# A change to a kernel

A Trainium2 kernel in raw Bass for eight cores. Each change is traced through the code before it is run; then its result is given, and at the end why.

## The inputs

From the reference program:

~~~python
kernel_name = 'mk_seq_preln_d1_jaxref_1024_a17713'
def setup_inputs(seed: int = 0):
    np.random.seed(seed)
    _w = jnp.asarray
    def _L0_attn_setup():
        import jax, jax.numpy as jnp
        import numpy as np
        import math
        N_HEADS = 16
        def _rope_tables(seq_len, head_dim):
            pos = jnp.arange(seq_len, dtype=jnp.float32)
            freqs = jnp.exp(jnp.arange(0, head_dim, 2, dtype=jnp.float32) * (-math.log(10000.0) / head_dim))
            angles = pos[:, None] * freqs[None, :]
            cos_emb = jnp.zeros((seq_len, head_dim), jnp.float32).at[:, 0::2].set(jnp.cos(angles))
            sin_emb = jnp.zeros((seq_len, head_dim), jnp.float32).at[:, 1::2].set(jnp.sin(angles))
            return (cos_emb, sin_emb)
        key = jax.random.key(seed)
        ks = jax.random.split(key, 5)
        B, S, D = (2, 2048, 1024)
        scale = 1.0 / math.sqrt(D)
        return {'x': jax.random.normal(ks[0], (B, S, D), jnp.float32), 'Wq': jax.random.normal(ks[1], (D, D), jnp.float32) * scale, 'Wk': jax.random.normal(ks[2], (D, D), jnp.float32) * scale, 'Wv': jax.random.normal(ks[3], (D, D), jnp.float32) * scale, 'Wo': jax.random.normal(ks[4], (D, D), jnp.float32) * scale}
    _L0_attn_in = _L0_attn_setup()
    def _L0_ffn_setup():
        import jax, jax.numpy as jnp
        import numpy as np
        EPS = 1e-05
        def rmsnorm(x):
            return x * jax.lax.rsqrt(jnp.mean(x * x, axis=-1, keepdims=True) + EPS)
        def act_quant(x):
            scale = 127.0 / jnp.clip(jnp.max(jnp.abs(x), axis=-1, keepdims=True), 1e-05)
            q = jnp.clip(jnp.round(x * scale), -128.0, 127.0) / scale
            return x + jax.lax.stop_gradient(q - x)
        def weight_quant(w):
            scale = 1.0 / jnp.clip(jnp.mean(jnp.abs(w)), 1e-05)
            q = jnp.clip(jnp.round(w * scale), -1.0, 1.0) / scale
            return w + jax.lax.stop_gradient(q - w)
        def bitlinear(x, w, b):
            xq = act_quant(rmsnorm(x))
            wq = weight_quant(w)
            return jnp.einsum('bsd,fd->bsf', xq, wq) + b
        key = jax.random.key(seed)
        k0, k1, k2 = jax.random.split(key, 3)
        B, S, D, F = (2, 8192, 1024, 4096)
        x = jax.random.normal(k0, (B, S, D), dtype=jnp.float32)
        w1 = jax.random.normal(k1, (F, D), dtype=jnp.float32) * (1.0 / np.sqrt(D))
        b1 = jnp.zeros((F,), dtype=jnp.float32)
        w2 = jax.random.normal(k2, (D, F), dtype=jnp.float32) * (1.0 / np.sqrt(F))
        b2 = jnp.zeros((D,), dtype=jnp.float32)
        return {'x': x, 'w1': w1, 'b1': b1, 'w2': w2, 'b2': b2}
    _L0_ffn_in = _L0_ffn_setup()
    _d = {
        "L0_attn_x": _L0_attn_in["x"],
        "L0_attn_Wq": _L0_attn_in["Wq"],
        "L0_attn_Wk": _L0_attn_in["Wk"],
        "L0_attn_Wv": _L0_attn_in["Wv"],
        "L0_attn_Wo": _L0_attn_in["Wo"],
        "L0_ffn_w1": _L0_ffn_in["w1"],
        "L0_ffn_b1": _L0_ffn_in["b1"],
        "L0_ffn_w2": _L0_ffn_in["w2"],
        "L0_ffn_b2": _L0_ffn_in["b2"],
    }
    _x0 = _d["L0_attn_x"]
    _d["L0_attn_x"] = jax.random.normal(jax.random.fold_in(jax.random.key(seed), 1), (4, 4096, 1024), dtype=_x0.dtype)
    del _x0
    return _d
~~~

## The kernel

This version passes the check below. Parts that the changes do not touch are left out, as marked.

~~~python
import math
from contextlib import ExitStack
import numpy as np
import concourse.bass as bass
import concourse.mybir as mybir
from concourse.bass_utils import run_bass_kernel_spmd
F32 = mybir.dt.float32
BF16 = mybir.dt.bfloat16
F16 = mybir.dt.float16
F8 = mybir.dt.float8e4
AF = mybir.ActivationFunctionType
ALU = mybir.AluOpType
AX = mybir.AxisListType.X
B, S, D, FF = 4, 4096, 1024, 4096
TQ = S // 2
NDC = D // 128
NP = 8
NTB = S // 512
NQB = TQ // 512
NKT = S // 128
NBLK = NQB * NP
NIT = NBLK * NKT
NTT = TQ // 128
EPS = 1e-5
RND = 1536.0
SCALE = 0.125
NE = 6
NKC = 9
# ... lines 29 to 40 stand in the diff
        self.slot_step = {}
# ... lines 42 to 47 stand in the diff
        self.rows_out(NTT - 1)
    def share(self, step):
        return RATE + {1: SHIFT, 2: -SHIFT}.get(step % (NKT // 2), 0.0)
    def new_slot(self, kind, t, i, n, cost):
        self.slot[(kind, t, i)] = len(self.slot)
        if self.step < NSTEP:
            for _ in range(n):
                if self.free > 0:
                    self.free -= 1
                    self.burst[self.step] += 1
                    continue
                while self.credit <= 0:
                    self.step += 1
                    self.credit += self.share(self.step)
                if self.step >= NSTEP:
                    return
                self.ops[self.step] += 1
                self.credit -= cost
            self.slot_step[(kind, t, i)] = self.step
# ... lines 67 to 72 stand in the diff
    def rows_out(self, t):
        for hf in range(2):
            self.new_slot("f2", t, hf, 32, 1.0)
    def rows_in(self, t, lo, hi):
        for fc in range(lo, hi):
            self.new_slot("f1", t, fc, 8, 1.0)
    def wo(self, t):
        for hf in range(2):
            self.new_slot("wo", t, hf, 8, 1.0)
    def one_block(self, fb):
        self.not_before((fb + 1) * STEPS + WO_STEP)
        t0 = 4 * fb
        self.wo(t0)
        self.ln[(fb, 0)] = self.step + 2
        if fb == NQB - 1:
            return self.last_block()
        for t in range(t0 + 1, t0 + 4):
            self.wo(t)
        self.ln[(fb, 1)] = self.step + 1
# ... lines 92 to 103 stand in the diff
        self.new_slot("t1", t0, 0, 8, TR_COST)
        for t in range(t0 + 1, NTT):
            self.wo(t)
# ... lines 107 to 115 left out
PLAN = Plan()
def build_nc():
    nc = bass.Bass("TRN2", target_bir_lowering=False)
    def din(name, shape):
        return nc.dram_tensor(name, shape, F32, kind="ExternalInput").ap()
    x_tm = din("x_tm", [S, D])
    wqE = din("wqE", [D, 512])
    wkE = din("wkE", [D, 512])
    wvT = din("wvT", [D, D])
    woT = din("woT", [D, D])
    w1T = din("w1T", [D, FF])
    w2T = din("w2T", [FF, D])
    b1r = din("b1r", [1, FF])
    b2r = din("b2r", [1, D])
# ... lines 130 to 132 left out
    hblk = din("hblk", [128, 128])
    y_out = nc.dram_tensor("y", [TQ, D], F32, kind="ExternalOutput").ap()
    kscr = nc.dram_tensor("kscr", [16, 2, 32, S], BF16).ap()
# ... lines 136 to 141 stand in the diff
            return stack.enter_context(nc.sbuf_tensor(name, shape, dtype))
        SEMS = [
            "sBAR", "dEYF", "dEYB", "dEYE", "dWk", "dWq", "dWv0", "dWv1", "dCS0",
            "dCS1", "dCS2", "dWOS",
            "dXa0", "dXa1", "dXa2", "dXa3", "dXa4", "dXa5", "dXa6", "dXa7",
            "dA0", "dA1", "dA2", "dA3", "aW1", "vST", "aR", "vZ", "gZ", "pZT", "aZT", "pKQ", "vKR",
            "aKS", "pN", "vN", "pV", "aVE", "dKS0", "dKS1", "dKS2", "dKS3", "dKS4",
# ... lines 149 to 156 stand in the diff
        SM = {n: st_all.enter_context(nc.semaphore(n)) for n in SEMS}
        eye_f = mk(st_all, "eye_f", [128, 128])
        eye_b = mk(st_all, "eye_b", [128, 128], BF16)
        eye_h = mk(st_all, "eye_h", [128, 128], F16)
        ones_f = mk(st_all, "ones_f", [128, 128])
        ones_b = mk(st_all, "ones_b", [128, 32], BF16)
        negG = mk(st_all, "negG", [128, NP])
# ... lines 164 to 189 left out
        Vp = [mk(st_all, "Vp0", [128, NKT, 128], BF16)]
# ... lines 191 to 238 left out
        def kv_pair(e, b, sem):
            qb, m = divmod(b, NP)
            e.dma_start(out=Kp[b % 2][:],
                        in_=kscr[2 * m:2 * m + 2].rearrange(
                            "h a f s -> (h a f) s")).then_inc(sem, 16)
            e.dma_start(out=Qp[b % 2][:],
                        in_=qscr[2 * m:2 * m + 2, :, :,
                                 qb * 512:(qb + 1) * 512].rearrange(
                            "h a f s -> (h a f) s")).then_inc(sem, 16)
        @block.sync
        def _(e):
            def load_rot(lo, hi, sem):
                e.dma_start(out=cos_s[:, lo:hi], in_=cosT[:, lo:hi]
                            ).then_inc(sem, 16)
                e.dma_start(out=sin_s[:, lo:hi], in_=sinT[:, lo:hi]
                            ).then_inc(sem, 16)
# ... lines 255 to 264 left out
            def store_v(tb, m, sem):
                e.dma_start(out=vscr[m, :, 4 * tb:4 * tb + 4, :],
                            in_=vst[tb % NVS][:, m, :, :]).then_inc(sem, 16)
# ... lines 268 to 304 left out
            for m in range(4, NP):
                store_v(NTB - 1, m, VSEM[1])
            e.wait_ge(VSEM[1], 16 * (NP * 2 + NP - 1))
        @block.gpsimd
        def _(e):
            def load_w(src, dst, sem):
                for hf in range(2):
                    e.dma_start(
                        out=dst[:, 4 * hf:4 * hf + 4, :],
                        in_=src[hf * 512:(hf + 1) * 512, :].rearrange(
                            "(c p) f -> p c f", p=128)).then_inc(sem, 16)
# ... lines 316 to 319 left out
            for hf in range(2):
                e.dma_start(
                    out=wv_b[:, :, hf * 512:(hf + 1) * 512],
                    in_=wvT[:, hf * 512:(hf + 1) * 512].rearrange(
                        "(c p) f -> p c f", p=128)
# ... lines 325 to 330 stand in the diff
                e.tensor_scalar(zb[t % 2][:], xs[t % 8][:],
                                mv[t % 4][:, 0:1], rs[t % 4][:, 0:1],
                                ALU.subtract, ALU.mult
# ... lines 334 to 337 left out
            for i in range(NVS):
                e.wait_ge(VSEM[i], 16 * NP * len(range(i, NTB - 1, NVS)))
            e.dma_start(out=Vp[0][:, 0:NKT - 4, :],
                        in_=vscr[0, :, 0:NKT - 4, :]).then_inc(SM["dP1"], 16)
        @block.vector
        def _(e):
# ... lines 344 to 348 left out
            e.memset(nrnd[:], -RND)
# ... lines 350 to 379 left out
            def normmax(n):
                tb, kind, i = KQ[n]
                dst = knm if kind == "k" else qnm
# ... lines 383 to 437 left out
        def _(e):
# ... lines 439 to 465 left out
            def evac_v(v):
                tb, i, hf = v_unit(v)
                e.wait_ge(SM["pV"], v + 1)
                if v % 8 == 0 and tb >= NVS:
                    e.wait_ge(VSEM[tb % NVS], 16 * NP * (tb // NVS))
# ... lines 471 to 547 left out
        def _(e):
# ... lines 549 to 566 left out
            def proj_kq(n):
# ... lines 568 to 573 left out
                for c in range(NDC):
                    mm = e.matmul(bank(n % 2), w[:, c, i * 128:(i + 1) * 128],
# ... lines 576 to 578 left out
                mm.then_inc(SM["pKQ"], 1)
            def proj_v(v):
# ... lines 581 to 587 left out
                for c in range(NDC):
                    mm = e.matmul(bank(2 + v % 2),
# ... lines 590 to 593 left out
                mm.then_inc(SM["pV"], 1)
# ... lines 595 to 656 left out
        w1q = mk(st_all, "w1q", [128, NDC, FF], F8)
        w2q = mk(st_all, "w2q", [128, 32, D], F8)
# ... lines 659 to 668 stand in the diff
        b2b = mk(st_all, "b2b", [128, D])
        Dn = mk(st_all, "Dn", [128, 512])
        Cn = mk(st_all, "Cn", [128, 512])
        Tn = mk(st_all, "Tn", [128, 512])
        wgt = mk(st_all, "wgt", [128, 1024], BF16)
        w2sum = mk(st_all, "w2sum", [128, 32])
# ... lines 675 to 679 left out
        s1c = mk(st_all, "s1c", [128, 4])
        k1c = mk(st_all, "k1c", [128, 4])
# ... lines 682 to 687 left out
        mx1 = mk(st_all, "mx1", [128, 1])
        rr = mk(st_all, "rr", [128, 1])
# ... lines 690 to 698 stand in the diff
        def cV(b):
            return bank(6 if b < NP and b % 2 else 4)
        def cD(b):
            return bank(7 if b < NP and b % 2 else 5)
        SLOT = PLAN.slot
        K0 = SLOT[("wo", NTT - 4, 0)]
        TAIL_BANKS = [6 + K0 % 2, 6 + (K0 + 1) % 2, 0, 1, 2, 3, 4, 5]
        TAIL = range(NTT - 4, NTT)
        DONE = {}
        n_act = 0
        for (kind, t, i), k in SLOT.items():
            if kind == "t2" and t in TAIL:
# ... lines 711 to 715 left out
        qe = [Et[i].ap().bitcast(F16) for i in (4, 5)]
        def spare(t):
            return t in TAIL and t % 2 == 1
        def hs(t, lo, n):
# ... lines 720 to 735 stand in the diff
        def _(e):
            def load_kvq(b):
                if b >= 2:
                    e.wait_ge(SM["pSC"], NKT * (b - 1))
                kv_pair(e, b, DK[b % 2])
                if b >= 2:
                    e.wait_ge(SM["pAV"], NKT * (b - 1))
                e.dma_start(out=Vp[b % 2][:], in_=vscr[b % NP]
# ... lines 744 to 753 stand in the diff
                            ).then_inc(SM["dWO"], 16)
# ... lines 755 to 774 stand in the diff
                                    ).then_inc(SM["dB"], 16)
                if p == STEPS - 1:
                    load_wo(0)
                if p == PLAN.ln[(p // STEPS - 1, 0)] if p >= STEPS else False:
                    flip1(4 * (p // STEPS - 1))
                for t in range(LATE):
                    if p == PLAN.gelu[t] and t % 4 < 3:
# ... lines 782 to 812 stand in the diff
                    e.dma_start(out=y1[t % NY][:],
                                in_=x_tm[t * 128:(t + 1) * 128, :]
                                ).then_inc(YL[t % NY], 16)
            def store_y(t):
                e.wait_ge(SM["vOUT"], t + 1)
# ... lines 818 to 823 stand in the diff
                e.tensor_tensor(y1[t % NY][:], y1[t % NY][:], b2b[:], ALU.add
                                ).then_inc(SM["gB2"], 1)
# ... lines 826 to 830 left out
            for i in range(NY):
                e.wait_ge(YS[i], 16 * len(range(i, NTT, NY)))
        @block.tensor
        def _(e):
            def score(it):
                b, j = divmod(it, NKT)
# ... lines 837 to 850 left out
            def values(it):
# ... lines 852 to 857 left out
                if j == 0:
                    if b >= 2:
                        e.wait_ge(SM["vEV"], b - 1 if b <= NP else b)
                    if b == 4:
                        e.wait_ge(SM["vW2s"], 2)
# ... lines 863 to 871 left out
            def sums(it):
                b, j = divmod(it, NKT)
                for r in range(4):
                    E = Et[(it + r % 2) % NE]
                    mm = e.matmul(cD(b)[32 * r:32 * r + 32, :], ones_b[:],
# ... lines 877 to 880 left out
                    if r >= 2:
                        mm.then_inc(SM["pAV"], 1)
# ... lines 883 to 887 left out
            def side():
                for fb in range(NQB):
                    e.wait_ge(SM["vCTX"], NP * (fb + 1))
                    e.wait_ge(SM["dWO"], 16 * (fb + 1))
                    for w in range(4):
                        t = 4 * fb + w
                        yield from heads(t)
                        if t == LATE:
                            yield from turn1(t)
                    if fb == NQB - 1:
                        break
                    for t in range(4 * fb, 4 * fb + 4):
# ... lines 900 to 903 left out
                for t in TAIL:
                    yield from ffn1(t, 0, 4)
                    if t > LATE:
# ... lines 907 to 912 left out
                yield from turn2(NTT - 1)
                for hf in range(2):
# ... lines 915 to 937 stand in the diff
                        if m == NP - 1:
                            mm.then_inc(SM["pX"], 1)
                        yield
            def turn1(t):
                k = SLOT[("t1", t, 0)]
                e.wait_ge(SM["vQ1"], t + 1)
                wait_slot(k)
# ... lines 945 to 951 stand in the diff
            def ffn1(t, lo, hi):
                if t >= LATE:
# ... lines 954 to 965 stand in the diff
                            mm.then_inc(SM["pX"], 1)
                        yield
# ... lines 968 to 974 stand in the diff
                            xbank(k).bitcast(F16)[:, c * 128:(c + 1) * 128],
                            q2row(t, q)[:, c * 128:(c + 1) * 128], eye_h[:])
                        if c == 7:
                            mm.then_inc(SM["pX"], 1)
                        yield
            def ffn2(t, hf):
                if hf == 0:
# ... lines 982 to 994 stand in the diff
                        mm.then_inc(SM["pX"], 1)
                    yield
            units = side()
            score(0)
            for p in range(NSTEP):
                s = p % (NKT // 2)
                if p < STEPS:
# ... lines 1002 to 1006 left out
                if p > STEPS:
                    score(2 * p)
                if p != STEPS:
# ... lines 1010 to 1020 left out
                if p == 58:
                    e.wait_ge(SM["vW2s"], 1)
                    e.wait_ge(SM["vEV"], 3)
                    e.matmul(bank(4)[:, 0:1], ones_f[:], w2s1[:], start=True,
                             stop=True, skip_group_check=True
                             ).then_inc(SM["pW2s"], 1)
# ... lines 1027 to 1032 left out
        def _(e):
            def ln_chain(fb, part):
                w = slice(1, 4) if part else slice(0, 1)
                e.wait_ge(SM["vLN"], 2 * fb + part + 1)
# ... lines 1037 to 1041 left out
            def gelu(t):
                for hf in range(2):
                    e.wait_ge(*DONE[SLOT[("f1", t, 4 * hf + 3)]])
# ... lines 1045 to 1053 left out
            for it in range(NIT):
                p = it // 2
                m = (it // NKT) % NP
                if p >= STEPS and it % 2 == 0:
# ... lines 1058 to 1060 left out
                    for t in range(NTT - 4):
                        if p == PLAN.gelu[t]:
                            gelu(t)
                        if p == PLAN.rms[t]:
# ... lines 1065 to 1073 left out
            for t in TAIL:
                gelu(t)
                for q in range(4):
                    e.drain()
                    e.activation(Et[q][:], hs(t, q * 1024, 1024),
                                 AF.Square, accum_out=ss4[:, q:q + 1])
                e.drain().then_inc(SM["aSQ"], 1)
                rms_chain(t)
                for q in range(4):
                    k = SLOT[("t2", t, q)]
# ... lines 1084 to 1090 stand in the diff
                                 ).then_inc(SM["aX"], 1)
        @block.vector
        def _(e):
            def ctx_copy(b):
                e.wait_ge(SM["pAV"], NKT * (b + 1))
# ... lines 1096 to 1104 left out
                e.tensor_tensor(Dn[:], Dn[:], Tn[:], ALU.add)
                e.drain()
            def ctx_recip(hf):
# ... lines 1108 to 1120 stand in the diff
                        e.drain()
                        e.reduce_sum(w2s1[:], w2sum[:], axis=AX
                                     ).then_inc(SM["vW2s"], 1)
                    return
                if g < 64:
                    c, q = divmod(g - 32, 4)
                    dst = w1q[:, c, q * 1024:(q + 1) * 1024]
                    th, nth = thr1, nthr1
                else:
# ... lines 1130 to 1139 stand in the diff
                e.wait_ge(SM["pW2s"], 1)
                e.tensor_scalar(a2m[:], bank(4)[:, 0:1], 1.0 / (D * FF), 1e-5,
                                ALU.mult, ALU.max)
                e.drain().then_inc(SM["vW2s"], 1)
                e.tensor_scalar(a2q[:], a2m[:], 1.0 / 127.0, None, ALU.mult)
                e.tensor_scalar(thr2[:], a2m[:], 0.5, None, ALU.mult)
                e.tensor_scalar(nthr2[:], a2m[:], -0.5, None, ALU.mult)
                e.drain()
            def ln_stats(t, w):
                yt = y1[t % NY]
# ... lines 1150 to 1152 left out
                e.reduce_max(mxn[:, w, 0:1], yt[:], axis=AX)
                e.tensor_reduce(mxn[:, w, 1:2], yt[:], AX, ALU.min)
                e.drain()
                e.bn_aggr(lnmv[:, w, :], bs2[:])
            def ln_scales(fb, part):
# ... lines 1158 to 1165 left out
                e.wait_ge(SM["aLN"], 2 * fb + part + 1)
                e.drain()
                e.tensor_tensor(tA[:, w], tA[:, w], r2[:, w], ALU.mult)
# ... lines 1169 to 1172 left out
                e.tensor_scalar(c1o[:, w], tA[:, w], a1q[:, 0:1], None,
                                ALU.mult)
                e.drain()
                e.scalar_tensor_tensor(s1c[:, w], r2[:, w], 127.0, tB[:, w],
                                       ALU.mult, ALU.mult)
                e.drain()
                e.tensor_tensor(tA[:, w], lnmv[:, w, 0], s1c[:, w], ALU.mult)
                e.drain()
                e.tensor_scalar(k1c[:, w], tA[:, w], -1.0, RND, ALU.mult,
                                ALU.add)
                e.drain()
# ... lines 1184 to 1205 stand in the diff
                e.reduce_max(hm[:, hf:hf + 1], hs(t, hf * 2048, 2048), axis=AX,
                             apply_absolute_value=True)
            def h_sums(t):
                if t in TAIL:
                    e.wait_ge(SM["aSQ"], t - TAIL[0] + 1)
                e.drain()
                e.reduce_sum(s2a[:], ss4[:], axis=AX).then_inc(SM["vSS"], 1)
                e.reduce_max(mx1[:], hm[:], axis=AX)
            def h_scales(t):
                e.wait_ge(SM["aRR"], t + 1)
                e.drain()
                e.tensor_scalar(am2[:], mx1[:], rr[:, 0:1], 1e-5, ALU.mult,
                                ALU.max)
                e.drain()
                e.tensor_scalar(c2o[t % 2][:], am2[:], a2q[:, 0:1], None,
                                ALU.mult)
                e.reciprocal(am2[:], am2[:])
                e.drain()
                e.scalar_tensor_tensor(s2c[:], rr[:], 127.0, am2[:], ALU.mult,
                                       ALU.mult)
# ... lines 1226 to 1242 stand in the diff
                    yh = y1[t % NY][:, i * 512:(i + 1) * 512]
                    if i == 0:
                        e.wait_ge(YL[t % NY], 16 * (t // NY + 1))
                    e.wait_ge(SM["pX"], k + 1)
                    e.tensor_tensor(yh, xbank(k), yh, ALU.add
# ... lines 1248 to 1253 left out
                elif kind == "t1":
                    e.wait_ge(SM["pX"], k + 1)
                    e.tensor_scalar(
                        q1f[:], xbank(k).bitcast(F16).rearrange(
                            "p (c q) -> p c q", q=128), RND, None,
                        ALU.subtract).then_inc(SM["vX"], 1)
                elif kind == "f1":
                    e.wait_ge(SM["pX"], k + 1)
                    e.scalar_tensor_tensor(
# ... lines 1263 to 1265 left out
                        ALU.add).then_inc(SM["vX"], 1)
# ... lines 1267 to 1278 left out
            def ffn2_out(t, hf):
                k = SLOT[("f2", t, hf)]
                yh = y1[t % NY][:, hf * 512:(hf + 1) * 512]
                if hf == 0:
                    e.wait_ge(SM["gB2"], t + 1)
                e.wait_ge(SM["pX"], k + 1)
                e.scalar_tensor_tensor(yh, xbank(k), c2o[t % 2][:, 0:1], yh,
                                       ALU.mult, ALU.add
# ... lines 1287 to 1290 left out
            for p in range(NIT // 2):
                qb, ls = divmod(p, STEPS)
                s = p % (NKT // 2)
                if p >= NKT // 2:
                    b = p // (NKT // 2) - 1
                    if s == 1:
# ... lines 1297 to 1306 stand in the diff
                        w2_scale()
                    continue
                if p == STEPS:
                    e.wait_ge(SM["dB"], 32)
                for u, step in PLAN.slot_step.items():
                    if step == p:
                        evac(*u)
# ... lines 1314 to 1323 stand in the diff
                        quant_rows(t)
                    if p == PLAN.rms[t] + 2:
# ... lines 1326 to 1331 left out
            for u in SLOT:
                if u in PLAN.slot_step:
# ... lines 1334 to 1357 left out
def kernel(L0_attn_x, L0_attn_Wq, L0_attn_Wk, L0_attn_Wv, L0_attn_Wo,
# ... lines 1359 to 1380 left out
    def own_first(a, qh, axis):
        lo, hi = np.split(a, 2, axis=axis)
        pair = (hi, lo) if qh else (lo, hi)
        return np.ascontiguousarray(np.concatenate(pair, axis=axis))
# ... lines 1385 to 1403 left out
~~~

## The check

Each version is built for the chip and then run in the instruction-level simulator with its race detector on. The run must end, and the outputs must be finite and agree with the reference within bounds. A version can fail by a data race, a semaphore race, a deadlock, NaN or inf, wrong values, a read of memory that it has not written, or a refusal by the build. The simulator fills memory that was never written with NaN and refuses most reads of bytes that still belong to an earlier tile.

## Change 1, to the kernel above

~~~diff
--- before.py
+++ after.py
@@ -29,12 +29,15 @@
 NVS = 3
 NY = 5
 STEPS = NP * NKT // 2
-RATE = 5.0
+RATE = 4.0
 SHIFT = 3.6
 TR_COST = 0.4
 WO_STEP = 5
-BURST = 26
+BURST = 28
 NSTEP = NQB * STEPS
+NCH = 96
+NEARLY = 80
+LATE_STEP = STEPS + 14
 class Plan:
     def __init__(self):
         self.slot = {}
@@ -42,6 +45,7 @@
         self.ops = [0] * NSTEP
         self.burst = [0] * NSTEP
         self.ln, self.gelu, self.rms = {}, {}, {}
+        self.stat = {}
         self.step, self.credit, self.free = STEPS, 0.0, 0
         for fb in range(NQB):
             self.one_block(fb)
@@ -67,6 +71,8 @@
     def not_before(self, step):
         if self.step < step:
             self.step, self.credit = step, self.share(step)
+    def after_copy(self, step):
+        return step + 1 if step % (NKT // 2) == 0 else step
     def turn(self, t):
         for k in range(4):
             self.new_slot("t2", t, k, 8, TR_COST)
@@ -92,12 +98,14 @@
         for t in range(t0, t0 + 4):
             self.rows_in(t, 0, 8)
             g = self.step + 1
-            self.gelu[t], self.rms[t] = g, g + 6
+            s0 = self.after_copy(g + 1)
+            s1 = self.after_copy(s0 + 1)
+            self.gelu[t], self.stat[t], self.rms[t] = g, (s0, s1), s1 + 4
             self.not_before(g)
             if t:
                 self.free = BURST
                 self.rows_out(t - 1)
-            self.not_before(g + 10)
+            self.not_before(s1 + 8)
         assert self.rms[t0 + 3] + 3 < (fb + 2) * STEPS, self.rms
     def last_block(self):
         t0 = NTT - 4
@@ -136,6 +144,8 @@
     qscr = nc.dram_tensor("qscr", [16, 2, 32, TQ], BF16).ap()
     vscr = nc.dram_tensor("vscr", [NP, 128, NKT, 128], BF16).ap()
     woscr = nc.dram_tensor("woscr", [D, D], BF16).ap()
+    q1scr = nc.dram_tensor("q1scr", [128, 4, 256], BF16).ap()
+    q2scr = nc.dram_tensor("q2scr", [2, 128, 4, 512], BF16).ap()
     st_all = ExitStack()
     with st_all:
         def mk(stack, name, shape, dtype=F32):
@@ -149,8 +159,8 @@
             "dKS5", "dKS6", "dKS7", "dKS8", "dKS9",
             "dVS0", "dVS1", "dVS2", "dVS7", "dV7", "dP0", "dP1", "dHB", "vG", "pG", "aG",
             "dK0", "dK1", "dV0", "dV1", "pSC", "aEX", "pAV", "vEV", "vCTX",
-            "dB", "dWs0", "dWs1", "dWs2", "dWs3", "vWq", "vW2s", "pW2s",
-            "dWO", "dT1", "dT2a", "dT2b", "dXr0", "dXr1", "dXr2", "dXr3", "dXr4", "dXr5",
+            "dB", "dWs0", "dWs1", "dWs2", "dWs3", "dWx0", "dWx1", "vWq", "vW2s", "pW2s",
+            "dWO", "dT1s", "dT1", "dT2s", "dT2", "dXr0", "dXr1", "dXr2", "dXr3", "dXr4", "dXr5",
             "pX", "vX", "aX", "aSQ", "vLN", "aLN", "vQ1", "gB2", "aGE", "vSS", "aRR",
             "vQ2", "vOUT", "dY0", "dY1", "dY2", "dY3", "dY4", "dY5",
         ]
@@ -325,6 +335,8 @@
                 ).then_inc(SM["dWv0" if hf == 0 else "dWv1"], 16)
             e.dma_start(out=eye_h[:], in_=eyef).then_inc(SM["dEYE"], 16)
             for t in range(4, NKT):
+                if t == 16:
+                    e.dma_start(out=woscr, in_=woT).then_inc(SM["dWOS"], 16)
                 e.wait_ge(SM["aR"], t + 1)
                 if t >= 2:
                     e.wait_ge(SM["pZT"], t - 1)
@@ -659,10 +671,11 @@
         Vp.append(mk(st_all, "Vp1", [128, NKT, 128], BF16))
         Et = [mk(st_all, f"Et{i}", [128, 1024], BF16) for i in range(NE)]
         h = mk(st_all, "h", [128, FF])
-        q1s = mk(st_all, "q1s", [128, D], F16)
-        q1f = mk(st_all, "q1f", [128, NDC, 128], BF16)
-        q2s = [mk(st_all, f"q2s{i}", [128, 1024], F16) for i in range(2)]
-        q2f = mk(st_all, "q2f", [128, 32, 128], BF16)
+        qs = mk(st_all, "qs", [128, 1024], F16)
+        q1t = mk(st_all, "q1t", [128, 1024], BF16)
+        q1f = mk(st_all, "q1f", [128, 1024], BF16)
+        q2t = mk(st_all, "q2t", [128, 2048], BF16)
+        q2f = mk(st_all, "q2f", [128, 4096], BF16)
         y1 = [mk(st_all, f"y1_{i}", [128, D]) for i in range(NY)]
         ctx = mk(st_all, "ctx", [128, NP, 512], BF16)
         b1b = mk(st_all, "b1b", [128, FF])
@@ -690,9 +703,16 @@
         am2 = mk(st_all, "am2", [128, 1])
         s2c = mk(st_all, "s2c", [128, 1])
         c2o = [mk(st_all, f"c2o{i}", [128, 1]) for i in range(2)]
+        wx = [mk(st_all, "wx", [128, 1024]), y1[NY - 1]]
         wst = [h[:, i * 1024:(i + 1) * 1024] for i in range(4)]
         wo_v = h.ap().bitcast(BF16)
         WSEM = [SM[f"dWs{i}"] for i in range(4)]
+        XWSEM = [SM[f"dWx{i}"] for i in range(2)]
+        def chunk_home(g):
+            if g < NEARLY:
+                return wst[g % 4], WSEM[g % 4], 16 * (g // 4 + 1)
+            i = g - NEARLY
+            return wx[i % 2][:], XWSEM[i % 2], 16 * (i // 2 + 1)
         YL = [SM[f"dXr{i}"] for i in range(NY)]
         YS = [SM[f"dY{i}"] for i in range(NY)]
         Sp = [PS[:, 0:1024], PS[:, 1024:2048]]
@@ -720,16 +740,25 @@
             if spare(t):
                 return hk[lo // 2048][:, lo % 2048:lo % 2048 + n]
             return h[:, lo:lo + n]
+        LATE = TAIL[0]
+        qsb = qs.ap().bitcast(BF16)
+        q1r = q1t.ap().bitcast(F16)
+        q2r = q2t.ap().bitcast(F16)
         def q2row(t, q):
-            if t in TAIL and q >= 2:
+            if q >= 2:
                 return qe[q - 2]
-            return q2s[q % 2][:]
-        def q2t(t):
-            return Vp[0] if spare(t) else q2f
-        q1b = q1s.ap().bitcast(BF16)
-        q2b = [x.ap().bitcast(BF16) for x in q2s]
-        DT2 = [SM["dT2a"], SM["dT2b"]]
-        LATE = TAIL[0]
+            return q2r[:, q * 1024:(q + 1) * 1024]
+        def q1rows(t, c, r):
+            if t >= LATE:
+                return q1f[:, c * 128:(c + 1) * 128]
+            return q1f[:, r * 256 + c * 32:r * 256 + c * 32 + 32]
+        def q2wide(t):
+            return Vp[0][:] if spare(t) else q2f[:].rearrange(
+                "p (c q) -> p c q", q=128)
+        def q2rows(t, c, r):
+            if t >= LATE:
+                return q2wide(t)[:, c, :]
+            return q2f[:, r * 1024 + c * 32:r * 1024 + c * 32 + 32]
         def xbank(k):
             return bank(6 + k % 2 if k < K0 else TAIL_BANKS[(k - K0) % 8])
         @block.sync
@@ -744,10 +773,10 @@
                             ).then_inc(DV[b % 2], 16)
             def load_wo(fb):
                 if fb == 0:
-                    e.wait_ge(SM["vWq"], 96)
+                    e.wait_ge(SM["vWq"], NEARLY)
                     e.wait_ge(SM["dWOS"], 16)
                 else:
-                    e.wait_ge(SM["vQ2"], 4 * 4 * fb)
+                    e.wait_ge(SM["vQ2"], 2 * 4 * fb)
                 e.dma_start(out=wo_v.rearrange("p (c f) -> p c f", f=1024)
                             [:, 0:NDC, :],
                             in_=woscr.rearrange("(c p) f -> p c f", p=128)
@@ -755,20 +784,38 @@
             def flip1(t):
                 e.wait_ge(SM["vQ1"], t + 1)
                 if t:
+                    e.wait_ge(SM["dT1"], 16 * t)
+                for g in range(4):
+                    e.dma_start(out=q1scr[32 * g:32 * g + 32].rearrange(
+                                    "i a x -> a i x"),
+                                in_=q1t[:, g * 256:(g + 1) * 256]
+                                ).then_inc(SM["dT1s"], 16)
+                e.wait_ge(SM["dT1s"], 64 * (t + 1))
+                if t:
                     e.wait_ge(SM["pX"], SLOT[("f1", t - 1, 7)] + 1)
-                e.dma_start_transpose(q1f[:], q1b).then_inc(SM["dT1"], 16)
-            def flip2(t, q):
-                e.wait_ge(SM["vQ2"], 4 * t + q + 1)
-                if t and q == 0:
+                e.dma_start(out=q1f[:], in_=q1scr.rearrange(
+                    "p a x -> p (a x)")).then_inc(SM["dT1"], 16)
+            def flip2(t, hf):
+                e.wait_ge(SM["vQ2"], 2 * t + hf + 1)
+                if t:
+                    e.wait_ge(SM["dT2"], 16 * (2 * t + hf - 1))
+                for g in range(4):
+                    e.dma_start(out=q2scr[hf, 32 * g:32 * g + 32].rearrange(
+                                    "i a x -> a i x"),
+                                in_=q2t[:, g * 512:(g + 1) * 512]
+                                ).then_inc(SM["dT2s"], 16)
+                e.wait_ge(SM["dT2s"], 64 * (2 * t + hf + 1))
+                if t and hf == 0:
                     e.wait_ge(SM["pX"], SLOT[("f2", t - 1, 1)] + 1)
-                e.dma_start_transpose(q2f[:, 8 * q:8 * q + 8, :], q2b[q % 2]
-                                      ).then_inc(DT2[q % 2], 16)
+                e.dma_start(out=q2f[:].rearrange("p (a x) -> p a x", a=4)
+                            [:, :, hf * 512:(hf + 1) * 512],
+                            in_=q2scr[hf]).then_inc(SM["dT2"], 16)
             load_kvq(1)
             for p in range(NSTEP):
                 b, s = divmod(p, NKT // 2)
                 if s == 0 and 1 <= b < NBLK - 1:
                     load_kvq(b + 1)
-                    if b == 1:
+                    if b == 5:
                         e.dma_start(out=b1b[:], in_=b1r.partition_broadcast(128)
                                     ).then_inc(SM["dB"], 16)
                         e.dma_start(out=b2b[:], in_=b2r.partition_broadcast(128)
@@ -782,31 +829,31 @@
                         flip1(t + 1)
                     if p == PLAN.rms[t]:
                         flip2(t, 0)
+                    if p == PLAN.rms[t] + 2:
                         flip2(t, 1)
-                    if p == PLAN.rms[t] + 2:
-                        flip2(t, 2)
-                        flip2(t, 3)
                     if p == PLAN.rms[t] + 3 and t % 4 == 3:
                         load_wo(t // 4 + 1)
         @block.gpsimd
         def _(e):
-            for g in range(96):
+            def load_chunk(g):
+                dst, sem, _ = chunk_home(g)
+                if g < 32 or g >= 64:
+                    c = g % 32
+                    e.dma_start(out=dst, in_=w2T[c * 128:(c + 1) * 128, :]
+                                ).then_inc(sem, 16)
+                else:
+                    c, q = divmod(g - 32, 4)
+                    e.dma_start(out=dst,
+                                in_=w1T[c * 128:(c + 1) * 128,
+                                        q * 1024:(q + 1) * 1024]
+                                ).then_inc(sem, 16)
+            for g in range(NEARLY):
                 if g >= 4:
                     e.wait_ge(SM["vWq"], g - 3)
-                if g == 64:
-                    e.dma_start(out=woscr, in_=woT).then_inc(SM["dWOS"], 16)
-                if g < 32 or g >= 64:
-                    c = g % 32
-                    e.dma_start(out=wst[g % 4],
-                                in_=w2T[c * 128:(c + 1) * 128, :]
-                                ).then_inc(WSEM[g % 4], 16)
-                else:
-                    c, q = divmod(g - 32, 4)
-                    e.dma_start(out=wst[g % 4],
-                                in_=w1T[c * 128:(c + 1) * 128,
-                                        q * 1024:(q + 1) * 1024]
-                                ).then_inc(WSEM[g % 4], 16)
+                load_chunk(g)
             def load_x(fb):
+                if fb == 1:
+                    e.wait_ge(SM["vWq"], NCH)
                 for t in range(4 * fb, 4 * fb + 4):
                     if t >= NY:
                         e.wait_ge(YS[t % NY], 16 * (t // NY))
@@ -818,6 +865,10 @@
                 e.dma_start(out=y_out[t * 128:(t + 1) * 128, :],
                             in_=y1[t % NY][:]).then_inc(YS[t % NY], 16)
             load_x(0)
+            for g in range(NEARLY, NCH):
+                if g >= NEARLY + 2:
+                    e.wait_ge(SM["vWq"], g - 1)
+                load_chunk(g)
             e.wait_ge(SM["dB"], 32)
             for t in range(NTT):
                 e.wait_ge(SM["vQ1"], t + 1)
@@ -915,23 +966,26 @@
                     yield from ffn2(NTT - 1, hf)
             def product(t, out, rows, w, start, stop):
                 if t >= LATE:
-                    return e.matmul(out, rows, w, start=start, stop=stop,
+                    return e.matmul(out, rows(0), w, start=start, stop=stop,
                                     skip_group_check=True)
                 for r in range(4):
-                    mm = e.matmul(out[32 * r:32 * r + 32, :],
-                                  rows[:, 32 * r:32 * r + 32], w,
+                    mm = e.matmul(out[32 * r:32 * r + 32, :], rows(r), w,
                                   start=start, stop=stop,
                                   tile_position=(0, 32 * r),
                                   skip_group_check=True)
                 return mm
+            def ctx_rows(t, m, r):
+                lo = t % 4 * 128
+                if t >= LATE:
+                    return ctx[:, m, lo:lo + 128]
+                return ctx[:, m, lo + 32 * r:lo + 32 * r + 32]
             def heads(t):
-                w = t % 4
                 for hf in range(2):
                     k = SLOT[("wo", t, hf)]
                     wait_slot(k)
                     for m in range(NP):
                         mm = product(
-                            t, xbank(k), ctx[:, m, w * 128:(w + 1) * 128],
+                            t, xbank(k), lambda r: ctx_rows(t, m, r),
                             wo_v[:, m * 1024 + hf * 512:
                                  m * 1024 + hf * 512 + 512],
                             m == 0, m == NP - 1)
@@ -945,7 +999,7 @@
                 for c in range(NDC):
                     mm = e.transpose(
                         xbank(k).bitcast(F16)[:, c * 128:(c + 1) * 128],
-                        q1s[:, c * 128:(c + 1) * 128], eye_h[:])
+                        q1r[:, c * 128:(c + 1) * 128], eye_h[:])
                     if c == NDC - 1:
                         mm.then_inc(SM["pX"], 1)
                     yield
@@ -954,12 +1008,14 @@
                     e.wait_ge(*DONE[SLOT[("t1", t, 0)]])
                 else:
                     e.wait_ge(SM["dT1"], 16 * (t + 1))
+                if t == 0:
+                    e.wait_ge(SM["vWq"], 64)
                 for fc in range(lo, hi):
                     k = SLOT[("f1", t, fc)]
                     wait_slot(k)
                     for c in range(NDC):
                         mm = product(
-                            t, xbank(k), q1f[:, c, :],
+                            t, xbank(k), lambda r: q1rows(t, c, r),
                             w1q[:, c, fc * 512:(fc + 1) * 512],
                             c == 0, c == NDC - 1)
                         if c == NDC - 1:
@@ -968,7 +1024,7 @@
             def turn2(t):
                 for q in range(4):
                     k = SLOT[("t2", t, q)]
-                    e.wait_ge(SM["vQ2"], 4 * t + q + 1)
+                    e.wait_ge(SM["vQ2"], 2 * LATE + 4 * (t - LATE) + q + 1)
                     wait_slot(k)
                     for c in range(8):
                         mm = e.transpose(
@@ -982,13 +1038,14 @@
                     if t >= LATE:
                         e.wait_ge(*DONE[SLOT[("t2", t, 3)]])
                     else:
-                        e.wait_ge(DT2[0], 32 * (t + 1))
-                        e.wait_ge(DT2[1], 32 * (t + 1))
+                        e.wait_ge(SM["dT2"], 32 * (t + 1))
+                if t == 0 and hf == 0:
+                    e.wait_ge(SM["vWq"], NCH)
                 k = SLOT[("f2", t, hf)]
                 wait_slot(k)
                 for fc in range(32):
                     mm = product(
-                        t, xbank(k), q2t(t)[:, fc, :],
+                        t, xbank(k), lambda r: q2rows(t, fc, r),
                         w2q[:, fc, hf * 512:(hf + 1) * 512],
                         fc == 0, fc == 31)
                     if fc == 31:
@@ -1084,7 +1141,7 @@
                     e.wait_ge(SM["pX"], k + 1)
                     if q == 0:
                         e.wait_ge(SM["pX"], SLOT[("f2", t - 2, 1)] + 1)
-                    e.activation(q2t(t)[:, 8 * q:8 * q + 8, :],
+                    e.activation(q2wide(t)[:, 8 * q:8 * q + 8, :],
                                  xbank(k).bitcast(F16).rearrange(
                                      "p (c q) -> p c q", q=128),
                                  AF.Identity, bias=nrnd[:]
@@ -1108,13 +1165,17 @@
                 e.reciprocal(Dn[:, hf * 256:(hf + 1) * 256],
                              Dn[:, hf * 256:(hf + 1) * 256])
             def ctx_mult(b):
+                if b % NP == 0 and b:
+                    e.wait_ge(SM["pX"],
+                              SLOT[("wo", 4 * (b // NP) - 1, 1)] + 1)
                 e.drain()
                 e.tensor_tensor(ctx[:, b % NP, :], Cn[:], Dn[:], ALU.mult
                                 ).then_inc(SM["vCTX"], 1)
             def w_chunk(g):
-                e.wait_ge(WSEM[g % 4], 16 * (g // 4 + 1))
+                src, sem, landed = chunk_home(g)
+                e.wait_ge(sem, landed)
                 if g < 32:
-                    e.reduce_sum(w2sum[:, g:g + 1], wst[g % 4], axis=AX,
+                    e.reduce_sum(w2sum[:, g:g + 1], src, axis=AX,
                                  apply_absolute_value=True
                                  ).then_inc(SM["vWq"], 1)
                     if g == 31:
@@ -1130,10 +1191,9 @@
                     dst = w2q[:, g - 64, :]
                     th, nth = thr2, nthr2
                 e.drain()
-                e.tensor_scalar(wgt[:], wst[g % 4], nth[:, 0:1], None,
-                                ALU.is_lt)
-                e.drain()
-                e.scalar_tensor_tensor(dst, wst[g % 4], th[:, 0:1], wgt[:],
+                e.tensor_scalar(wgt[:], src, nth[:, 0:1], None, ALU.is_lt)
+                e.drain()
+                e.scalar_tensor_tensor(dst, src, th[:, 0:1], wgt[:],
                                        ALU.is_gt, ALU.subtract,
                                        saturate=False).then_inc(SM["vWq"], 1)
             def w2_scale():
@@ -1184,22 +1244,31 @@
             def quant1(t):
                 w = t % 4
                 e.drain()
+                if t >= LATE:
+                    e.wait_ge(SM["dT1s"], 64 * LATE)
+                    e.tensor_scalar(q1r, y1[t % NY][:], s1c[:, w:w + 1],
+                                    k1c[:, w:w + 1], ALU.mult, ALU.add
+                                    ).then_inc(SM["vQ1"], 1)
+                    return
+                e.tensor_scalar(qs[:], y1[t % NY][:], s1c[:, w:w + 1],
+                                k1c[:, w:w + 1], ALU.mult, ALU.add)
+                e.drain()
+                e.tensor_scalar(qsb, qs[:], RND, None, ALU.subtract)
                 if t:
-                    e.wait_ge(SM["dT1"], 16 * min(t, LATE))
-                q = e.tensor_scalar(q1s[:], y1[t % NY][:], s1c[:, w:w + 1],
-                                    k1c[:, w:w + 1], ALU.mult, ALU.add)
-                if t < LATE:
-                    e.drain()
-                    q = e.tensor_scalar(q1b, q1s[:], RND, None, ALU.subtract)
-                q.then_inc(SM["vQ1"], 1)
+                    e.wait_ge(SM["dT1s"], 64 * t)
+                e.drain()
+                e.transpose(q1t[:].rearrange("p (g c j) -> p c g j", c=NDC,
+                                             j=32),
+                            qsb.rearrange("p (c g i) -> p c g i", c=NDC, i=32)
+                            ).then_inc(SM["vQ1"], 1)
             def h_stats(t, hf):
                 e.wait_ge(SM["aGE"], 2 * t + hf + 1)
                 e.drain()
                 for q in range(2) if t not in TAIL else ():
                     hq = h[:, hf * 2048 + q * 1024:hf * 2048 + (q + 1) * 1024]
-                    if t and hf == 0:
-                        e.wait_ge(DT2[q], 32 * t)
-                    e.scalar_tensor_tensor(q2s[q][:], hq, 1.0, hq, ALU.mult,
+                    if q:
+                        e.drain()
+                    e.scalar_tensor_tensor(qs[:], hq, 1.0, hq, ALU.mult,
                                            ALU.mult,
                                            accum_out=ss4[:, 2 * hf + q:
                                                          2 * hf + q + 1])
@@ -1226,17 +1295,30 @@
                 e.drain()
             def quant2(t, q):
                 e.drain()
-                if t > LATE and q == 0:
-                    e.wait_ge(SM["pX"], SLOT[("t2", t - 1, 3)] + 1)
-                if t <= LATE and q < (4 if t < LATE else 2) and t + q // 2:
-                    e.wait_ge(DT2[q % 2], 32 * t + 16 * (q // 2))
-                r = e.tensor_scalar(q2row(t, q), hs(t, q * 1024, 1024),
-                                    s2c[:, 0:1], RND, ALU.mult, ALU.add)
-                if t < LATE:
-                    e.drain()
-                    r = e.tensor_scalar(q2b[q % 2], q2row(t, q), RND, None,
-                                        ALU.subtract)
-                r.then_inc(SM["vQ2"], 1)
+                if t >= LATE:
+                    if t > LATE and q == 0:
+                        e.wait_ge(SM["pX"], SLOT[("t2", t - 1, 3)] + 1)
+                    if t == LATE and q == 0:
+                        e.wait_ge(SM["dT2s"], 64 * 2 * LATE)
+                    e.tensor_scalar(q2row(t, q), hs(t, q * 1024, 1024),
+                                    s2c[:, 0:1], RND, ALU.mult, ALU.add
+                                    ).then_inc(SM["vQ2"], 1)
+                    return
+                e.tensor_scalar(qs[:], hs(t, q * 1024, 1024), s2c[:, 0:1],
+                                RND, ALU.mult, ALU.add)
+                e.drain()
+                e.tensor_scalar(qsb, qs[:], RND, None, ALU.subtract)
+                if q % 2 == 0 and t + q:
+                    e.wait_ge(SM["dT2s"], 64 * (2 * t + q // 2))
+                e.drain()
+                lo = q % 2 * 256
+                r = e.transpose(q2t[:].rearrange("p (g x) -> p g x", g=4)
+                                [:, :, lo:lo + 256].rearrange(
+                                    "p g (c j) -> p c g j", j=32),
+                                qsb.rearrange("p (c g i) -> p c g i", c=NDC,
+                                             i=32))
+                if q % 2 == 1:
+                    r.then_inc(SM["vQ2"], 1)
             def evac(kind, t, i):
                 k = SLOT[(kind, t, i)]
                 if kind == "wo":
@@ -1297,10 +1379,10 @@
                         ctx_copy(b)
                     if s in (2, 3):
                         ctx_recip(s - 2)
-                    if s == 4:
+                    if s == (7 if b % NP == 0 and b else 4):
                         ctx_mult(b)
                 if qb == 0:
-                    while g < 96 and 4 * g < 3 * (ls + 1):
+                    while g < NEARLY and 8 * g < 5 * (ls + 1):
                         w_chunk(g)
                         g += 1
                     if ls == 60:
@@ -1314,10 +1396,13 @@
                 for (fb, part), step in PLAN.ln.items():
                     if p == step:
                         norm_rows(fb, part)
+                while g < NCH and 5 * (g - NEARLY) <= 2 * (p - LATE_STEP):
+                    w_chunk(g)
+                    g += 1
                 for t in range(NTT - 4):
-                    if p == PLAN.gelu[t] + 1:
+                    if p == PLAN.stat[t][0]:
                         h_stats(t, 0)
-                    if p == PLAN.gelu[t] + 2:
+                    if p == PLAN.stat[t][1]:
                         h_stats(t, 1)
                         h_sums(t)
                     if p == PLAN.rms[t]:
~~~

### Trace

1. Hunks in order.
- Constants: RATE 4.0, BURST 28, NCH 96, NEARLY 80, LATE_STEP 142.
- Plan: `stat`, `after_copy`, `rms = s1 + 4`, next row block from `s1 + 8`.
- DRAM `q1scr`, `q2scr`. Semaphores dWx0/1, dT1s, dT2s and dT2 come in; dT2a/b go.
- The `woscr` cast moves to the first gpsimd block at t == 16.
- Tiles: `qs`, `q1t`, 2-D `q1f`, `q2t`, 2-D `q2f`, `wx`; `chunk_home` and the row helpers.
- Sync: `flip1`/`flip2` become DRAM round trips; b1b/b2b load at b == 5; `load_wo` thresholds change.
- Gpsimd: 80 early chunks, then 16 late ones; `load_x(1)` waits vWq 96.
- Tensor: `product` takes a row function; new vWq and dT2 waits.
- Vector: block transposes in quant1/quant2, late chunks, ctx_mult at s == 7 with a pX wait.

2. Does the planner's assert `self.rms[t0 + 3] + 3 < (fb + 2) * STEPS` hold? For fb 0, the start is step 133 with credit 4. wo(0) takes 133-136, so ln0 = 138. The other 48 wo ops end at 148 (145 takes 8, 146 takes none), so ln1 = 149. rows_in(0) ends at 164, g = 165, stats 166/167, rms 171, next start 175. t=1: ends 190, g = 191, stats 193/194, rms 198; rows_out(0) spans 191-199; next 202. t=2: ends 217, rms 224; rows_out(1) ends 225; next 228. t=3: ends 243, g = 244, rms 250. 253 < 256 holds, and later blocks repeat it 128 steps on.

3. Is the new layout right? The vector transpose turns 32x32 blocks, so `q1t[32a+i, (g,c,j)]` holds token 32a+j, feature 128c+32g+i. The store puts it at `q1scr[32g+i, a, (c,j)]`. The load gives `q1f[p, a*256+c*32+j]`, feature 128c+p. `q1rows` reads `r*256 + c*32`: tokens of group r, matching `w1q[:, c, ...]`. For q2, x = (q%2)*256+c*32+j in a 512 run, loaded at `r*1024 + hf*512 + x`, which is r*1024+fc*32 with fc = 8q+c. `q2rows` agrees.

4. Do the q1 buffers race? quant1(t) waits dT1s 64*t before overwriting q1t; flip1 issues four stores of 16 and waits for all 64*(t+1) before loading. The q1scr rewrite waits dT1 16*t, where exactly t loads exist. The q1f overwrite waits pX of f1(t-1,7). At LATE = 12, q1r shares q1t, and 64*12 covers all twelve flips.

5. Can `e.wait_ge(SM["dT2"], 16 * (2 * t + hf - 1))` be met by mixed increments? flip2(0,0) and flip2(0,1) put two loads in flight, and the wait at t=1, hf=0 asks for only 16. The DMA page of the Trainium skill warns that increments of two transfers in flight may add up to such a count. Before it, however, sync waits vQ2 >= 3, set by quant2(1,1) at about p=198. In vector order the f2(0,0) evacuation at p=191 comes earlier; it waits pX, and that product waited dT2 32. All 32 are therefore in already. For hf=1 the wait is 16*2t, likewise known complete. No mix decides it.

6. q2t: quant2 with even q waits 64*(2t+q//2). t=0, q=2 needs flip2(0,0)'s stores, which need vQ2 1, incremented at q=1: no cycle. Odd q writes columns 256 on in each group, disjoint from even q. flip2(t,0) stores before waiting on f2(t-1,1), so vector is not held by that PE wait. In the tail, turn2 waits 24 + 4*(t-12)+q+1, matching two increments per early t and four per late one. `load_wo` waits 8*fb, consistent.

7. qs is shared by h_stats, quant1 and quant2, all on vector. Each use opens with a drain; h_stats adds `if q: e.drain()`; the in-place bf16 rewrite has one on either side. On this count qs is ordered.

8. Late chunks: chunk 80 goes to wx, 81 to y1[4], alternating. Reload of g waits vWq >= g-1, so g-2 is consumed; each dWx has one load outstanding. y1[4] is next used by `load_x(1)`, after vWq 96. Vector runs chunk 80 at p=142 and 95 at p=180; f2(0,0) starts at 191 and PE waits NCH there. Gpsimd reaches the gB2 work after roughly p=175, and ffn2_out(0,0) needs it at 191. Early pace: chunk 79 has 632 < 635, so ls=126; chunk 31 runs at ls=49, ahead of the PE matmul at 58. h is free for `wo_v` at vWq 80. No cycle appears.

9. ctx_mult(8) runs at p = 151, waiting for wo(3,1), planned at 148 and evacuated before. Blocks 16 and 24 fall alike. PE up to 148 needs nothing from p=151, so this closes with the write-after-read ordered.

10. SBUF bytes per partition, visible tiles: Vp 16384, Kp and Qp (by their DMA shapes) 18432, w1q and w2q 65536, Et 12288, h 16384, the q tiles 18432, y1 20480, ctx 8192, b1b 16384, b2b 4096, Dn/Cn/Tn 6144, wgt 2048, wx 4096: 208896. eye, ones and negG add 1632, w2sum 128: 210656 against about 212992. About 2.3 KB remains for the [128, few] tiles; the left-out declarations cannot be totalled, so a narrow risk stays.

11. Operand shapes. The unchanged t1 evacuation writes `q1f[:]`, now [128, 1024], from a [128, 8, 128] view. The stores pair [4, 32, 256] with [128, 256]. Counts and order agree (both q1f patterns are contiguous, and dim a outer, i inner follows partition 32a+i), so the data would be right. Whether the builder insists on equal shapes, the Trainium skill does not say. Partitions on the SBUF side are stepped only by dim 0, as its SBUF page requires. The vector transposes use three free dims with runs of 32, 2-byte, SBUF to SBUF, which the 32x32 path allows.

12. Remaining places: the woscr cast is issued from gpsimd, as casting DMAs must be, and dWOS 16 gates its reader. b1b/b2b load at p=80, before the dB wait at p=128. The LATE quant2 waits dT2s 64*24, all flips. The left-out gelu lines are unseen; vector itself orders h reuse, since f1 evacuation follows quant2 with drains between.

13. Weighing: no race, cycle or wrong index was found. What remains is build refusal by shape or space. The riskiest access is the q2scr rewrite behind the loose dT2 count, closed by `e.wait_ge(SM["vQ2"], 2 * t + hf + 1)` through the f2 evacuation. The forecast is a pass, with a refusal by the build next.

Verdict before the run: it passes the check (chance of passing: 66 in 100).

### Result

The version passed the check. It also gave the right result on a Trainium2 chip.

## Why change 1 passed

A near version failed with a data race:

~~~text
RaceCondition: Single-core race (core 0)
WRITE(qs) without proper synchronization with prior op WRITE(qs) which is DVE instruction #580, but this WRITE is only synchronized with DVE instructions through #579.
Prior Instruction I-26064 : DVE TensorScalarPtr out=[dt.float16@qs_set:[[1024, 128], [1, 1024]], dt.float32@ss4_set:[[4, 128], [1, 1]]] in=[dt.float32@h_set:[[4096, 128], [1, 1024]], 1, dt.float32@h_set:[[4096, 128], [1, 1024]]] op0=AluOpType.mult reverse0=False op1=AluOpType.mult reverse1=False apply_transpose=False is_tensor_scalar_addr=False is_scalar_tensor_tensor=True is_tensor_tensor_scan=False negate_second_output=False 
[cut]
~~~

From that version to this one:

~~~diff
--- before.py
+++ after.py
@@ -1267,4 +1267,6 @@
                 for q in range(2) if t not in TAIL else ():
                     hq = h[:, hf * 2048 + q * 1024:hf * 2048 + (q + 1) * 1024]
+                    if q:
+                        e.drain()
                     e.scalar_tensor_tensor(qs[:], hq, 1.0, hq, ALU.mult,
                                            ALU.mult,
~~~

The single scratch tile `qs` is the weakest place. In `h_stats` the loop `for q in range(2)` issues two `e.scalar_tensor_tensor(qs[:], hq, 1.0, hq, ...)` back to back on the Vector engine. The earlier kernel wrote `q2s[q][:]`, two different tiles, so the two passes needed nothing between them. With one `qs`, only `if q: e.drain()` stands between the two writes. The opening `e.drain()` of `h_stats` covers the next call and whatever came before.

The near version lacks just that guarded drain. Its message names a prior WRITE(qs) by DVE #580, a TensorScalarPtr reading `h` with accumulation into `ss4`, and a second WRITE(qs) synchronized only through #579. The second writer is cut off in the message, but the diff identifies it: the only change is a drain before the q = 1 pass, and with it the fault is gone, so the second writer is that pass. The opening drain of `h_stats` had covered instructions only up to #579.

The deciding rule comes from the message: program order on the Vector engine does not order two writes for the detector. The Trainium skill's VectorE page points the same way, saying that the flush after each op is not a data-visibility fence, but it measures reads of fresh data, not write after write. Here the data in `qs` is dead; only the `ss4` columns are used, and those differ. What the near version would do on a chip was not run.

`quant1` and `quant2` drain between every use of `qs`.

The trace in hindsight. The forecast was right. Step 7 decided it: it quoted `if q: e.drain()` and checked the drains around each other use of `qs`, though it did not say that without the line two dead writes would collide. The pass settles the open doubts of steps 10 and 11: the tiles fit, and the builder accepts `q1f[:]` against the three-dimensional view and the `[4, 32, 256]` stores. Steps 5, 8, 9 and 12 lean in part on left-out scheduling lines for when evacuation and quantization run.

To carry over. When two alternating scratch tiles are merged into one, check each pair of successive same-engine writes to it, even when the written data is never read, for a drain or semaphore between them.
